# A change to a kernel

A Trainium2 kernel in raw Bass. Each change is traced through the code before it is run; then its result is given, and at the end why.

## The inputs

From the reference program:

~~~python
kernel_name = 'mk_decoder_postln_d1_seqx_r4_d3e54d'
~~~

The reference program's inputs, by name, type and shape:

~~~text
x: float32 [8, 256, 512]
ctx_2048: float32 [8, 256, 512]
L0_attn_Wi: float32 [512, 512]
L0_attn_Wf: float32 [512, 512]
L0_attn_Wg: float32 [512, 512]
L0_attn_w_norm: float32 [512]
L0_attn_Wo: float32 [512, 512]
L0_xattn_w: float32 [512]
L0_xattn_u: float32 [512]
L0_ffn_w_gate_up: float32 [2816, 512]
L0_ffn_w_down: float32 [512, 1408]
~~~

## The kernel

This version passes the check below. Parts that the changes do not touch are left out, as marked.

~~~python
import concourse.bass as bass
from concourse import mybir
from contextlib import ExitStack
F32 = mybir.dt.float32
F32R = mybir.dt.float32r
F16 = mybir.dt.float16
BF16 = mybir.dt.bfloat16
ALU = mybir.AluOpType
ACT = mybir.ActivationFunctionType
AX = mybir.AxisListType
P = 128
BATCHES, T, D, I = 8, 256, 512, 1408
DB = D // P
TB = T // P
IB = I // P
# ... lines 16 to 21 left out
CHUNKS = [(0, 512), (512, 512), (1024, I - 1024)]
NC = len(CHUNKS)
UP_LOADS = 2 * IB // 2
LOADS = UP_LOADS + DB
# ... lines 26 to 31 stand in the diff
    with ctx:
        def sb(name, shape, dt=F32):
            return ctx.enter_context(nc.sbuf_tensor(name, shape, dt))
        def sem(name):
            return ctx.enter_context(nc.semaphore(name))
        def wait(eng, s, value):
            if not isinstance(value, int) or value > 0:
                eng.wait_ge(s, value)
        def wait_apart(eng, s, value):
            eng.wait_ge(consts_ready, 1)
# ... lines 42 to 48 left out
        zero_bias = sb("zero_bias", [P, 1])
# ... lines 50 to 54 left out
        w_col = sb("w_col", [P, DB])
        u_col = sb("u_col", [P, DB])
        decay_col = sb("decay_col", [P, DB])
        past_bias = sb("past_bias", [P, DB])
        now_bias = sb("now_bias", [P, DB])
# ... lines 60 to 68 left out
        x_sb = sb("x_sb", [P, TB, D])
# ... lines 70 to 74 left out
        z1 = inp[:, :, :].rearrange("p (t a) c -> p t (a c)", t=TB)
        msq = sb("msq", [P, TB])
        rms = sb("rms", [P, TB])
# ... lines 78 to 114 left out
        proj_ps = ctx.enter_context(nc.psum_tensor("proj_ps", [P, 2, 512], F32))
        turn_ps = ctx.enter_context(nc.psum_tensor("turn_ps", [P, 1024], F32))
        slot_ps = ctx.enter_context(nc.psum_tensor("slot_ps", [P, 2, 1024], F32))
# ... lines 118 to 138 left out
        halves = list(staging)
        identity_zeroed = sem("identity_zeroed")
        identity_ready = sem("identity_ready")
        consts_ready = sem("consts_ready")
        cols_loaded = sem("cols_loaded")
# ... lines 144 to 146 left out
        ig_low = sem("ig_low")
        wo_low_ready = sem("wo_low_ready")
        biases_ready = sem("biases_ready")
        decay_col_ready = sem("decay_col_ready")
        row_loaded = [sem(f"row_loaded{r}") for r in range(RING)]
        row_max_ready = sem("row_max_ready")
        row_scale_ready = sem("row_scale_ready")
        row_inv_ready = sem("row_inv_ready")
        rows_rounded = sem("rows_rounded")
        rows_turned = sem("rows_turned")
        rows_kept = sem("rows_kept")
        scales_spread = sem("scales_spread")
        scales_kept = sem("scales_kept")
        xT_loaded = sem("xT_loaded")
        x_loaded = sem("x_loaded")
# ... lines 162 to 177 left out
        rms_ready = sem("rms_ready")
        wo_done = sem("wo_done")
        z1_ready = sem("z1_ready")
# ... lines 181 to 186 left out
        k_turned = sem("k_turned")
        e_past_ready = sem("e_past_ready")
        e_now_ready = sem("e_now_ready")
        ev_past_ready = sem("ev_past_ready")
# ... lines 191 to 201 left out
        y_ready = sem("y_ready")
# ... lines 203 to 311 left out
        def _(pe):
# ... lines 313 to 319 left out
            def project(b, k):
                m, half = k // 2, k % 2
                if k == 0:
                    pe.wait_ge(x_high_ready, b + 1)
                    pe.wait_ge(x_low_ready, b + 1)
                if isinstance(b, int) and b == 0:
                    pe.wait_ge(half_high, 2 * m + 2)
                    if m == 0:
                        pe.wait_ge(f_low, 2)
                    else:
                        pe.wait_ge(ig_low, 2 * m)
                if k < 2:
                    wait(pe, z1_ready, b * TB - TB + k + 1)
                else:
                    pe.wait_ge(proj_read, b * PROJ + k - 1)
                for j in range(2):
                    e = slice((half * 2 + j) * P, (half * 2 + j + 1) * P)
                    last = product(proj_ps[:, k % 2, j * T:(j + 1) * T],
                                   [(proj_high[:, m, d, e], proj_low[:, m, d, e],
                                     x_high[:, d, :], x_low[:, d, :]) for d in range(DB)])
                last.then_inc(proj_done, 1)
# ... lines 341 to 387 left out
            def mlp_up(b, par, t, chunks=range(NC)):
                n = b * TB + t
                for c in chunks:
                    at, width = CHUNKS[c]
# ... lines 392 to 394 left out
                    if c == 0:
                        if t == 0:
                            pe.wait_ge(xq_ready, b + 1)
                        if isinstance(n, int) and n == 0:
                            pe.wait_ge(rows_kept, LOADS)
                            pe.wait_ge(scales_kept, SPREADS)
                        wait(pe, hq_ready, n - 1)
                    elif c == 1:
                        wait(pe, down_read, n - 1)
                    else:
                        pe.wait_ge(mlp_read, n * NC + 1)
# ... lines 406 to 413 left out
            def turn_hidden(n, t, chunks):
                s = (t + 1 + NC) % 2
                pe.wait_ge(hid_rounded, n + 1)
                pe.wait_ge(mlp_read, chunks - 1)
# ... lines 418 to 422 left out
            def mlp_down(n, t, chunks):
                s = (t + NC) % 2
                pe.wait_ge(mlp_read, chunks)
                pe.wait_ge(hq_ready, n + 1)
                for i in range(IB):
                    last = nc.tensor.matmul(slot_ps[:, s, 0:D], hqT[:, i, :], w2q[:, i, :],
# ... lines 429 to 436 stand in the diff
                    for a in range(2):
                        for d in range(DB):
# ... lines 439 to 441 left out
                else:
                    for i in range(IB):
                        last = nc.tensor.transpose(slot_16(q % 2, I)[:, i * P:(i + 1) * P],
                                                   low_halves(r[:, i * P:(i + 1) * P]),
# ... lines 446 to 463 stand in the diff
                    project(b + 2, 0)
                    project(b + 2, 1)
                if before:
                    turn_hidden(n - 1, 1, n * NC + NC)
                if stage1:
                    project(b + 2, 2)
# ... lines 470 to 481 stand in the diff
                    sum_squares(b + 2)
                    project_out(b + 2, 1)
                mlp_down(n, 0, n * NC + 2 * NC)
                if stage2:
# ... lines 486 to 492 stand in the diff
            turn_rows(1)
            project(0, 4)
            turn_rows(2)
            project(0, 5)
# ... lines 497 to 502 left out
            project(1, 0)
            turn_rows(7)
            project(1, 1)
            turn_keys(0)
            turn_rows(8)
            project(1, 2)
            turn_rows(9)
# ... lines 510 to 515 stand in the diff
            turn_values(0)
            turn_rows(13)
            project_out(1, 0)
            sum_squares(1)
# ... lines 520 to 527 stand in the diff
                iteration(b, 0)
                iteration(b + 1, 1)
            iteration(BATCHES - 2, 0, stage1=False)
            iteration(BATCHES - 1, 1, stage1=False, stage2=False)
            pe.wait_ge(down_read, TILES - 1)
            turn_hidden(TILES - 1, 1, TILES * NC)
            mlp_down(TILES - 1, 1, TILES * NC)
        @block.scalar
        def _(act):
            def read_projection(b, k):
                m = k // 2
                e = slice(k % 2 * 2, k % 2 * 2 + 2)
                act.wait_ge(proj_done, b * PROJ + k + 1)
                if m == 1:
                    wait(act, x1_ready, b * TB)
                if m == 2:
                    wait(act, sumsq_done, b)
# ... lines 545 to 549 left out
                else:
                    nc.scalar.activation(dst[:, e, :], src, ACT.Silu,
                                         bias=zero_bias[:, :]).then_inc(proj_read, 1)
            def split_x(b):
                act.wait_ge(xT_loaded, b * 16 + 16)
                wait(act, proj_done, b * PROJ)
                nc.scalar.activation(x_high[:, :, :], forget[:, :, :], ACT.Identity,
                                     bias=zero_bias[:, :]).then_inc(x_high_ready, 1)
            def split_states(b):
                act.wait_ge(xg_ready, b + 1)
                wait(act, wo_done, b * TB)
                nc.scalar.activation(xg_high[:, :, :], inp[:, :, :], ACT.Identity,
                                     bias=zero_bias[:, :]).then_inc(xg_high_ready, 1)
            def split_half(k):
                m, half = k
                act.wait_ge(half_loaded[k], 16)
                if m == OUT_PROJ:
                    act.wait_ge(cols_loaded, 48)
                    for j in range(2):
                        e = 2 * half + j
                        last = nc.scalar.activation(wo_high[:, e, :], staging[k][:, j, :],
                                                    ACT.Identity, bias=zero_bias[:, :],
                                                    scale=w_norm_col[:, e:e + 1])
                else:
                    last = nc.scalar.activation(proj_high[:, m, 2 * half:2 * half + 2, :],
                                                staging[k], ACT.Identity, bias=zero_bias[:, :])
                last.then_inc(half_high, 1)
            def square(b):
# ... lines 578 to 599 stand in the diff
                                     bias=zero_bias[:, :]).then_inc(ln_ready, 1)
                act.wait_ge(ln_ready, b + 1)
                nc.scalar.activation(rec[:, :, :], rec[:, :, :], ACT.Exp, bias=zero_bias[:, :],
                                     scale=-1.0).then_inc(rec_ready, 1)
            def read_inputs(b, par):
                act.wait_ge(xq_turned, b + 1)
# ... lines 606 to 614 stand in the diff
                                         scale=x2_scale[:, par, t:t + 1]).then_inc(silu_ready, 1)
            def round_hidden(n, t):
                act.wait_ge(hid_inv_ready, n + 1)
                nc.scalar.activation(hid_buf(t), hid_buf(t), ACT.Identity, bias=round_bias[:, :],
                                     scale=hid_inv[:, t:t + 1]).then_inc(hid_rounded, 1)
            def read_hidden(n, t):
                act.wait_ge(hq_turned, n + 1)
                wait(act, down_done, n)
                nc.scalar.activation(hqT[:, :, :].rearrange("p i t -> p (i t)"),
                                     slot_16((t + 1 + NC) % 2, I), ACT.Identity,
                                     bias=half_bias[:, :]).then_inc(hq_ready, 1)
            def keep_rows(q):
# ... lines 627 to 630 left out
                else:
                    o = (q - UP_LOADS) * P
                    dst = w2q[:, :, o:o + P]
                    src = slot_16(q % 2, I).rearrange("p (i o) -> p i o", i=IB)
                nc.scalar.activation(dst, src, ACT.Identity,
                                     bias=half_bias[:, :]).then_inc(rows_kept, 1)
            def keep_scales(k):
# ... lines 638 to 665 stand in the diff
                    read_projection(b + 2, 4)
# ... lines 667 to 688 stand in the diff
            read_projection(0, 1)
            split_half((OUT_PROJ, 0))
            split_half((OUT_PROJ, 1))
# ... lines 692 to 702 left out
            split_x(1)
            keep_rows(6)
# ... lines 705 to 718 stand in the diff
            keep_rows(11)
# ... lines 720 to 730 stand in the diff
                iteration(b, 0)
                iteration(b + 1, 1)
            iteration(BATCHES - 2, 0, stage1=False)
            iteration(BATCHES - 1, 1, stage1=False, stage2=False)
            round_hidden(TILES - 1, 1)
            read_hidden(TILES - 1, 1)
        @block.gpsimd
        def _(pool):
# ... lines 739 to 743 left out
            def split_half(k):
                m, half = k
                pool.wait_ge(half_high, 2 * m + half + 1)
                d = slice(2 * half, 2 * half + 2)
                nc.gpsimd.tensor_tensor(proj_low[:, m, d, :], staging[k],
                                        proj_high[:, m, d, :].bitcast(F32),
                                        ALU.subtract).then_inc(ig_low, 1)
            def sum_blocks(b):
                pool.wait_ge(sq_ready, b + 1)
                nc.gpsimd.tensor_tensor(sq[:, 0:2, :], sq[:, 0:2, :], sq[:, 2:4, :],
                                        ALU.add).then_inc(sq_pair_ready, 1)
                pool.wait_ge(sq_pair_ready, b + 1)
                nc.gpsimd.tensor_tensor(sq[:, 0, :], sq[:, 0, :], sq[:, 1, :],
                                        ALU.add).then_inc(sq_sum_ready, 1)
# ... lines 758 to 773 left out
            def denominator(b):
                pool.wait_ge(q_ready, b + 1)
                pool.wait_ge(e_now_ready, b + 1)
                nc.gpsimd.tensor_tensor(q_state[:, 0:DB * T], q_state[:, 0:DB * T], flat(e_now),
                                        ALU.add).then_inc(den_summed, 1)
                pool.wait_ge(den_summed, b + 1)
                nc.gpsimd.tensor_tensor(den[:, :, 0], ones[:, 0:DB], ones[:, 0:DB],
                                        ALU.mult).then_inc(den_ready, 1)
            def newton(b):
                pool.wait_ge(rec_ready, b + 1)
                nc.gpsimd.tensor_tensor(den, den, rec[:, :, :],
                                        ALU.mult).then_inc(newton_ready, 1)
            def rstd_2(b):
                pool.wait_ge(ve2_ready, b + 1)
                wait(pool, x2_ready, b * TB)
                nc.gpsimd.tensor_tensor(rstd2[:, :], ve2[:, :], minus_half[:, :],
                                        ALU.pow).then_inc(rstd2_ready, 1)
            def hidden(b, t, chunks=range(NC)):
                n = b * TB + t
                for c in chunks:
                    at, width = CHUNKS[c]
                    pool.wait_ge(silu_ready, n * NC + c + 1)
                    pool.wait_ge(mlp_read, n * NC + c + 1)
                    hid = hid_buf(t)[:, at:at + width]
                    nc.gpsimd.tensor_tensor(hid, hid, gate_buf[:, at:at + width],
                                            ALU.mult).then_inc(hid_ready, 1)
            def residual_3(n, par, t):
                pool.wait_ge(down_read, n + 1)
                nc.gpsimd.tensor_tensor(z3[:, t, :], z3[:, t, :], x2[:, par, t, :],
                                        ALU.add).then_inc(z3_ready, 1)
            def rstd_3(n, t):
                pool.wait_ge(ve3_ready, n + 1)
                wait(pool, y3_ready, n - 1)
# ... lines 807 to 824 stand in the diff
                    sum_blocks(b + 2)
# ... lines 826 to 832 stand in the diff
            nc.gpsimd.memset(ones[:, :], 1.0)
            nc.gpsimd.memset(minus_half[:, :], -0.5)
# ... lines 835 to 838 left out
            nc.gpsimd.memset(zero_bias[:, :], 0.0).then_inc(consts_ready, 1)
# ... lines 840 to 845 left out
            nc.gpsimd.wait_ge(identity_zeroed, 2)
# ... lines 847 to 854 stand in the diff
            rstd_1(0)
# ... lines 856 to 874 left out
        def _(dve):
            def split_half(k):
                m, half = k
                dve.wait_ge(half_high, 2 * m + half + 1)
                d = slice(2 * half, 2 * half + 2)
                if m == OUT_PROJ:
                    for j in range(2):
                        e = 2 * half + j
                        last = nc.vector.scalar_tensor_tensor(
                            wo_low[:, e, :], staging[k][:, j, :], w_norm_col[:, e:e + 1],
                            wo_high[:, e, :].bitcast(F32), ALU.mult, ALU.subtract)
                    last.then_inc(wo_low_ready, 1)
                else:
                    nc.vector.tensor_tensor(proj_low[:, m, d, :], staging[k],
                                            proj_high[:, m, d, :].bitcast(F32),
                                            ALU.subtract).then_inc(f_low, 1)
            def forget_gate(b):
# ... lines 892 to 902 stand in the diff
                nc.vector.tensor_tensor_scan(flat(inp), flat(forget), flat(inp), 0.0, ALU.mult,
                                             ALU.subtract).then_inc(h_ready, 1)
            def gating(b):
                dve.wait_ge(h_ready, b + 1)
                dve.wait_ge(proj_read, b * PROJ + 6)
                nc.vector.tensor_tensor(flat(inp), flat(inp), flat(gate),
                                        ALU.mult).then_inc(xg_ready, 1)
# ... lines 910 to 913 left out
            def mean_square(b):
                dve.wait_ge(sumsq_done, b + 1)
# ... lines 916 to 930 stand in the diff
                    last = nc.vector.bn_stats(stats1[:, t, :], z1[:, t, :])
# ... lines 932 to 937 left out
                wait(dve, rstd1_ready, b)
                nc.vector.tensor_scalar(ve1[:, :], mv1[:, :, 1], EPS, None,
                                        ALU.add).then_inc(ve1_ready, 1)
            def normalise_1(b):
                dve.wait_ge(rstd1_ready, b + 1)
                wait(dve, k_turned, b)
                if isinstance(b, int) and b == 0:
                    dve.wait_ge(ig_low, 4)
                for t in range(TB):
# ... lines 947 to 969 stand in the diff
                                        ALU.add).then_inc(num_summed, 1)
                dve.wait_ge(num_summed, b + 1)
                nc.vector.tensor_copy(num[:, :, 0:1], c_sb[:, :, 0:1]).then_inc(num_ready, 1)
            def divide(b):
                dve.wait_ge(rec_ready, b + 1)
# ... lines 975 to 988 stand in the diff
                last.then_inc(stats2_ready, 1)
                wait_apart(dve, stats2_ready, b + 1)
                for t in range(TB):
                    last = nc.vector.bn_aggr(mv2[:, t, :], stats2[:, t, :])
                last.then_inc(mv2_ready, 1)
                dve.wait_ge(mv2_ready, b + 1)
# ... lines 995 to 1007 stand in the diff
                dve.wait_ge(x2_max_ready, b + 1)
                wait(dve, silu_ready, (b - 1) * TB * NC)
                wait(dve, hid_inv_ready, (b - 1) * TB)
                nc.vector.tensor_scalar(x2_scale[:, par, :], x2_max[:, :], 1.0 / QMAX, QEPS,
# ... lines 1012 to 1017 stand in the diff
                                                   x2_inv[:, t:t + 1], ROUND, ALU.mult, ALU.add)
                last.then_inc(x2_rounded, 1)
            def scale_products(b, t, chunks=range(NC)):
                n = b * TB + t
                for c in chunks:
                    at, width = CHUNKS[c]
                    dve.wait_ge(mlp_done, n * NC + c + 1)
                    if c == 0:
                        if isinstance(n, int) and n == 0:
                            dve.wait_ge(scales_kept, SPREADS)
                        wait(dve, hid_ready, n * NC)
                        wait(dve, hq_turned, n - 1)
                    s = (t + c) % 2
                    nc.vector.tensor_tensor(gate_buf[:, at:at + width], slot_ps[:, s, 0:width],
                                            scale_rows[:, at:at + width],
                                            ALU.mult).then_inc(gate_scaled, 1)
                    nc.vector.tensor_tensor(hid_buf(t)[:, at:at + width],
# ... lines 1035 to 1045 stand in the diff
                dve.wait_ge(hid_raw_ready, n + 1)
                wait(dve, down_read, n - 1)
                nc.vector.tensor_scalar(hid_scale[:, t:t + 1], hid_raw[:, :], 1.0 / QMAX, QEPS,
                                        ALU.mult, ALU.max).then_inc(hid_scale_ready, 1)
                dve.wait_ge(hid_scale_ready, n + 1)
                nc.vector.reciprocal(hid_rec[:, :], hid_scale[:, t:t + 1]).then_inc(hid_rec_ready, 1)
                dve.wait_ge(hid_rec_ready, n + 1)
                wait(dve, hid_rounded, n - 1)
                nc.vector.tensor_scalar(hid_inv[:, t:t + 1], hid_rec[:, :],
                                        x2_scale[:, par, t:t + 1], None,
                                        ALU.mult).then_inc(hid_inv_ready, 1)
            def read_down(n, b, t):
                dve.wait_ge(down_done, n + 1)
                wait(dve, out_stored[t], b * 16)
                s = (t + NC) % 2
                nc.vector.scalar_tensor_tensor(z3[:, t, :], slot_ps[:, s, 0:D],
                                               hid_scale[:, t:t + 1], scale_rows[:, 2 * I:],
                                               ALU.mult, ALU.mult).then_inc(down_read, 1)
            def layer_norm_3(n, t):
# ... lines 1065 to 1069 left out
                wait(dve, rstd3_ready, n - 1)
                nc.vector.tensor_scalar(ve3[:, t:t + 1], mv3[:, t, 1:2], EPS, None,
                                        ALU.add).then_inc(ve3_ready, 1)
            def normalise_3(n, t):
                dve.wait_ge(rstd3_ready, n + 1)
                nc.vector.tensor_scalar(y3[:, t, :], z3[:, t, :], mv3[:, t, 0:1],
                                        rstd3[:, t:t + 1], ALU.subtract,
                                        ALU.mult).then_inc(y3_ready, 1)
            def round_rows(q):
# ... lines 1079 to 1089 left out
                nc.vector.tensor_scalar(row_scale[:, cols], row_max[:, cols], 1.0 / QMAX, QEPS,
                                        ALU.mult, ALU.max).then_inc(row_scale_ready, 1)
                dve.wait_ge(row_scale_ready, q + 1)
# ... lines 1093 to 1095 left out
                for a in range(n):
                    c = cols.start + a
# ... lines 1098 to 1187 stand in the diff
            iteration(0, 0, before=False)
            iteration(1, 1)
            with dve.Fori(2, BATCHES - 2, 2) as b:
                iteration(b, 0)
# ... lines 1192 to 1197 stand in the diff
            read_down(TILES - 1, BATCHES - 1, 1)
            layer_norm_3(TILES - 1, 1)
# ... lines 1200 to 1238 left out
~~~

## The check

Each version is built for the chip and then run in the instruction-level simulator with its race detector on. The run must end, and the outputs must be finite and agree with the reference within bounds. A version can fail by a data race, a semaphore race, a deadlock, NaN or inf, wrong values, a read of memory that it has not written, or a refusal by the build. The simulator fills memory that was never written with NaN and refuses most reads of bytes that still belong to an earlier tile.

## Change 1, to the kernel above

~~~diff
--- before.py
+++ after.py
@@ -26,6 +26,7 @@
 RING = 3
 ROWS = 2 * IB + DB
 SPREADS = (ROWS + 3) // 4
+EARLY_SPREADS = UP_LOADS // 2
 PROJ = 6
 def decoder_layer(nc, xT, x, cT, wfT, wiT, wgT, w_norm, woT, w, u, w_gate_up, w_down, out):
     ctx = ExitStack()
@@ -429,8 +430,12 @@
                                             start=(i == 0), stop=(i == IB - 1))
                 last.then_inc(down_done, 1)
             def turn_rows(q):
+                if q == 0:
+                    pe.wait_ge(identity_ready, 1)
                 pe.wait_ge(rows_rounded, q + 1)
                 wait(pe, rows_kept, q - 1)
+                if q >= UP_LOADS:
+                    pe.wait_ge(scales_kept, EARLY_SPREADS)
                 r = ring[:, q % RING, :]
                 if q < UP_LOADS:
                     o = slot_16(q % 2, 2 * D).rearrange("p (d a o) -> p d a o", d=DB, a=2)
@@ -446,18 +451,22 @@
                                                    identity16[:, :])
                 last.then_inc(rows_turned, 1)
             def spread_scales(k):
-                s = (LOADS + k) % 2
-                pe.wait_ge(rows_kept, LOADS)
+                if k < EARLY_SPREADS:
+                    pe.wait_ge(row_scale_ready, 2 * k + 2)
+                else:
+                    pe.wait_ge(rows_kept, LOADS)
                 wait(pe, scales_kept, k - 1)
                 for j in range(min(4, ROWS - 4 * k)):
                     r = 4 * k + j
-                    last = nc.tensor.matmul(slot_ps[:, s, j * P:(j + 1) * P],
+                    last = nc.tensor.matmul(slot_ps[:, k % 2, 512 + j * P:512 + (j + 1) * P],
                                             row_scale[:, r:r + 1].to_broadcast([P, P]),
                                             identity[:, :], start=True, stop=True)
                 last.then_inc(scales_spread, 1)
             def iteration(b, par, stage1=True, stage2=True, before=True):
                 n = b * TB
-                mlp_up(b, par, 0)
+                mlp_up(b, par, 0, [0])
+                mlp_up(b, par, 0, [1])
+                mlp_up(b, par, 0, [2])
                 if stage2:
                     turn_keys(b + 1)
                 if stage1:
@@ -470,12 +479,14 @@
                 if before:
                     mlp_down(n - 1, 1, n * NC + NC)
                 if stage1:
-                    for k in range(3, PROJ):
-                        project(b + 2, k)
+                    project(b + 2, 3)
+                    project(b + 2, 4)
+                    project(b + 2, 5)
                 mlp_up(b, par, 1, [0])
                 if stage2:
                     turn_values(b + 1)
-                mlp_up(b, par, 1, [1, 2])
+                mlp_up(b, par, 1, [1])
+                mlp_up(b, par, 1, [2])
                 turn_hidden(n, 0, n * NC + 2 * NC)
                 if stage1:
                     project_out(b + 2, 0)
@@ -486,7 +497,6 @@
                     turn_inputs(b + 1)
             project(0, 0)
             project(0, 1)
-            pe.wait_ge(identity_ready, 1)
             project(0, 2)
             turn_rows(0)
             project(0, 3)
@@ -510,6 +520,8 @@
             project(1, 3)
             turn_rows(10)
             project(1, 4)
+            for q in range(0, 5):
+                spread_scales(q)
             turn_rows(11)
             project(1, 5)
             turn_rows(12)
@@ -520,8 +532,8 @@
             project_out(1, 1)
             turn_rows(14)
             turn_inputs(0)
-            for k in range(SPREADS):
-                spread_scales(k)
+            for q in range(5, 7):
+                spread_scales(q)
             iteration(0, 0, before=False)
             iteration(1, 1)
             with pe.Fori(2, BATCHES - 2, 2) as b:
@@ -578,22 +590,27 @@
                 act.wait_ge(xg_ready, b + 1)
                 nc.scalar.activation(sq[:, :, :], inp[:, :, :], ACT.Square,
                                      bias=zero_bias[:, :]).then_inc(sq_ready, 1)
-            def exp_keys(b):
-                nc.scalar.preload_act_table_set("natural_log_exp_and_others")
+            def exp_past(b):
                 act.wait_ge(k_turned, b + 1)
                 wait(act, y_ready, b)
                 if isinstance(b, int) and b == 0:
                     act.wait_ge(ig_low, 4)
+                    act.wait_ge(biases_ready, 2)
                 for c in range(DB):
                     last = nc.scalar.activation(e_past[:, c, :], turn_feat[:, c, :], ACT.Exp,
                                                 bias=past_bias[:, c:c + 1])
                 last.then_inc(e_past_ready, 1)
+            def exp_now(b):
+                act.wait_ge(k_turned, b + 1)
+                wait(act, y_ready, b)
+                if isinstance(b, int) and b == 0:
+                    act.wait_ge(ig_low, 4)
+                    act.wait_ge(biases_ready, 2)
                 for c in range(DB):
                     last = nc.scalar.activation(e_now[:, c, :], turn_feat[:, c, :], ACT.Exp,
                                                 bias=now_bias[:, c:c + 1])
                 last.then_inc(e_now_ready, 1)
             def reciprocal(b):
-                nc.scalar.preload_act_table_set("natural_log_exp_and_others")
                 act.wait_ge(den_ready, b + 1)
                 act.wait_ge(ev_now_ready, b + 1)
                 nc.scalar.activation(rec[:, :, :], den[:, :, :], ACT.Ln,
@@ -606,9 +623,10 @@
                 wait(act, mlp_done, (b - 1) * TB * NC)
                 nc.scalar.activation(xqT[:, par, :, :], turn_16, ACT.Identity,
                                      bias=half_bias[:, :]).then_inc(xq_ready, 1)
-            def silu(b, par, t):
+            def silu(b, par, t, chunks=range(NC)):
                 n = b * TB + t
-                for c, (at, width) in enumerate(CHUNKS):
+                for c in chunks:
+                    at, width = CHUNKS[c]
                     act.wait_ge(gate_scaled, n * NC + c + 1)
                     g = gate_buf[:, at:at + width]
                     nc.scalar.activation(g, g, ACT.Silu, bias=zero_bias[:, :],
@@ -638,28 +656,42 @@
                 n = min(4, ROWS - 4 * k) * P
                 act.wait_ge(scales_spread, k + 1)
                 nc.scalar.activation(scale_rows[:, 4 * k * P:4 * k * P + n],
-                                     slot_ps[:, (LOADS + k) % 2, 0:n], ACT.Identity,
+                                     slot_ps[:, k % 2, 512:512 + n], ACT.Identity,
                                      bias=zero_bias[:, :]).then_inc(scales_kept, 1)
+            def decay():
+                act.wait_ge(cols_loaded, 48)
+                nc.scalar.activation(decay_col[:, :], w_col[:, :], ACT.Exp,
+                                     bias=zero_bias[:, :]).then_inc(decay_col_ready, 1)
+            def exp_tables():
+                nc.scalar.preload_act_table_set("natural_log_exp_and_others")
+            def silu_tables():
+                nc.scalar.preload_act_table_set("silu_and_others")
             def iteration(b, par, stage1=True, stage2=True, before=True):
+                n = b * TB
                 if stage1:
                     split_x(b + 2)
-                silu(b, par, 0)
+                silu(b, par, 0, [0])
+                silu(b, par, 0, [1])
+                silu(b, par, 0, [2])
                 if before:
-                    round_hidden(b * TB - 1, 1)
+                    round_hidden(n - 1, 1)
                 if stage2:
-                    exp_keys(b + 1)
-                silu_tables()
+                    exp_tables()
+                    exp_past(b + 1)
+                    exp_now(b + 1)
+                    silu_tables()
                 if stage1:
                     read_projection(b + 2, 0)
                     read_projection(b + 2, 1)
                 if before:
-                    read_hidden(b * TB - 1, 1)
+                    read_hidden(n - 1, 1)
                 if stage1:
                     read_projection(b + 2, 2)
-                round_hidden(b * TB, 0)
+                round_hidden(n, 0)
                 if stage1:
                     read_projection(b + 2, 3)
                 if stage2:
+                    exp_tables()
                     reciprocal(b + 1)
                     silu_tables()
                 if stage1:
@@ -667,22 +699,21 @@
                     read_projection(b + 2, 5)
                     split_states(b + 2)
                     square(b + 2)
-                silu(b, par, 1)
-                read_hidden(b * TB, 0)
+                silu(b, par, 1, [0])
+                silu(b, par, 1, [1])
+                silu(b, par, 1, [2])
+                read_hidden(n, 0)
                 if stage2:
                     read_inputs(b + 1, 1 - par)
-            def silu_tables():
-                nc.scalar.preload_act_table_set("silu_and_others")
             act.wait_ge(consts_ready, 1)
             split_x(0)
             split_half((0, 0))
             split_half((0, 1))
-            act.wait_ge(cols_loaded, 48)
-            nc.scalar.activation(decay_col[:, :], w_col[:, :], ACT.Exp,
-                                 bias=zero_bias[:, :]).then_inc(decay_col_ready, 1)
-            silu_tables()
+            exp_tables()
+            decay()
             split_half((1, 0))
             split_half((1, 1))
+            silu_tables()
             read_projection(0, 0)
             split_half((2, 0))
             split_half((2, 1))
@@ -705,14 +736,18 @@
             read_projection(1, 0)
             keep_rows(7)
             read_projection(1, 1)
-            act.wait_ge(biases_ready, 2)
-            exp_keys(0)
+            exp_tables()
+            exp_past(0)
+            exp_now(0)
             keep_rows(8)
             silu_tables()
             read_projection(1, 2)
             keep_rows(9)
             read_projection(1, 3)
             keep_rows(10)
+            for q in range(0, 5):
+                keep_scales(q)
+            exp_tables()
             reciprocal(0)
             silu_tables()
             read_projection(1, 4)
@@ -720,11 +755,11 @@
             read_projection(1, 5)
             split_states(1)
             square(1)
-            for q in range(12, LOADS):
+            for q in range(12, 15):
                 keep_rows(q)
             read_inputs(0, 0)
-            for k in range(SPREADS):
-                keep_scales(k)
+            for q in range(5, 7):
+                keep_scales(q)
             iteration(0, 0, before=False)
             iteration(1, 1)
             with act.Fori(2, BATCHES - 2, 2) as b:
@@ -807,18 +842,21 @@
                 nc.gpsimd.tensor_tensor(rstd3[:, t:t + 1], ve3[:, t:t + 1], minus_half[:, 0:1],
                                         ALU.pow).then_inc(rstd3_ready, 1)
             def iteration(b, par, stage1=True, stage2=True, before=True):
+                n = b * TB
                 if stage1:
                     split_x(b + 2)
-                hidden(b, 0)
+                hidden(b, 0, [0])
+                hidden(b, 0, [1])
+                hidden(b, 0, [2])
                 if before:
-                    residual_3(b * TB - 2, 1 - par, 0)
-                    rstd_3(b * TB - 2, 0)
+                    residual_3(n - 2, 1 - par, 0)
+                    rstd_3(n - 2, 0)
                 if stage2:
                     past_values(b + 1)
                     denominator(b + 1)
                 if before:
-                    residual_3(b * TB - 1, 1 - par, 1)
-                    rstd_3(b * TB - 1, 1)
+                    residual_3(n - 1, 1 - par, 1)
+                    rstd_3(n - 1, 1)
                 if stage2:
                     newton(b + 1)
                 if stage1:
@@ -826,7 +864,8 @@
                 hidden(b, 1, [0])
                 if stage2:
                     rstd_2(b + 1)
-                hidden(b, 1, [1, 2])
+                hidden(b, 1, [1])
+                hidden(b, 1, [2])
                 if stage1:
                     rms_scale(b + 2)
                     rstd_1(b + 2)
@@ -847,8 +886,10 @@
             nc.gpsimd.tensor_copy(identity16[:, :], identity[:, :]).then_inc(identity_ready, 1)
             pool.wait_ge(consts_ready, 1)
             split_x(0)
-            for k in halves[2:6]:
-                split_half(k)
+            split_half((1, 0))
+            split_half((1, 1))
+            split_half((2, 0))
+            split_half((2, 1))
             sum_blocks(0)
             rms_scale(0)
             split_x(1)
@@ -892,11 +933,12 @@
                 dve.wait_ge(proj_read, b * PROJ + 2)
                 nc.vector.tensor_scalar(flat(forget), flat(forget), 0.5, 0.5, ALU.mult,
                                         ALU.add).then_inc(forget_ready, 1)
-            def recurrence(b):
+            def weigh_inputs(b):
                 dve.wait_ge(forget_ready, b + 1)
                 dve.wait_ge(proj_read, b * PROJ + 4)
                 nc.vector.scalar_tensor_tensor(flat(inp), flat(forget), 1.0, flat(inp),
                                                ALU.subtract, ALU.mult).then_inc(inp_ready, 1)
+            def recurrence(b):
                 dve.wait_ge(inp_ready, b + 1)
                 nc.vector.memset(forget[:, :, 0:1], 0.0).then_inc(forget_cut, 1)
                 dve.wait_ge(forget_cut, b + 1)
@@ -916,15 +958,14 @@
                 wait(dve, rms_ready, b)
                 nc.vector.tensor_scalar(msq[:, :], sumsq_ps, 1.0 / D, EPS, ALU.mult,
                                         ALU.add).then_inc(msq_ready, 1)
-            def residual_1(b):
-                for t in range(TB):
-                    dve.wait_ge(wo_done, b * TB + t + 1)
-                    if t == 0:
-                        dve.wait_ge(rms_ready, b + 1)
-                        dve.wait_ge(x_loaded, b * 16 + 16)
-                    nc.vector.scalar_tensor_tensor(z1[:, t, :], proj_ps[:, t, :], rms[:, t:t + 1],
-                                                   x_sb[:, t, :], ALU.mult,
-                                                   ALU.add).then_inc(z1_ready, 1)
+            def residual_1(b, t):
+                dve.wait_ge(wo_done, b * TB + t + 1)
+                if t == 0:
+                    dve.wait_ge(rms_ready, b + 1)
+                    dve.wait_ge(x_loaded, b * 16 + 16)
+                nc.vector.scalar_tensor_tensor(z1[:, t, :], proj_ps[:, t, :], rms[:, t:t + 1],
+                                               x_sb[:, t, :], ALU.mult,
+                                               ALU.add).then_inc(z1_ready, 1)
             def layer_norm_1(b):
                 for t in range(TB):
                     dve.wait_ge(z1_ready, b * TB + t + 1)
@@ -947,23 +988,32 @@
                     nc.vector.tensor_scalar(x1[:, t, :], z1[:, t, :], mv1[:, t, 0:1],
                                             rstd1[:, t:t + 1], ALU.subtract,
                                             ALU.mult).then_inc(x1_ready, 1)
-            def states(b):
+            def now_values(b):
                 dve.wait_ge(e_now_ready, b + 1)
                 dve.wait_ge(c_loaded, b * 16 + 16)
                 wait(dve, xq_turned, b)
                 nc.vector.tensor_tensor(flat(num), flat(e_now), flat(c_sb),
                                         ALU.mult).then_inc(ev_now_ready, 1)
+            def sum_weights(b):
+                if isinstance(b, int) and b == 0:
+                    dve.wait_ge(decay_col_ready, 1)
                 dve.wait_ge(ev_past_ready, b + 1)
                 for c in range(DB):
                     last = nc.vector.tensor_tensor_scan(
                         e_past[:, c, :], decay_col[:, c:c + 1].to_broadcast([P, T]),
                         e_past[:, c, :], 0.0, ALU.mult, ALU.add)
                 last.then_inc(q_ready, 1)
+            def sum_values(b):
+                if isinstance(b, int) and b == 0:
+                    dve.wait_ge(decay_col_ready, 1)
+                    dve.wait_ge(consts_ready, 1)
+                dve.wait_ge(ev_past_ready, b + 1)
                 for c in range(DB):
                     last = nc.vector.tensor_tensor_scan(
                         ev_past[:, c, :], decay_col[:, c:c + 1].to_broadcast([P, T]),
                         ev_past[:, c, :], 0.0, ALU.mult, ALU.add)
                 last.then_inc(p_ready, 1)
+            def numerator(b):
                 dve.wait_ge(p_ready, b + 1)
                 dve.wait_ge(ev_now_ready, b + 1)
                 nc.vector.tensor_tensor(flat(num), p_state[:, 0:DB * T], flat(num),
@@ -975,14 +1025,16 @@
                 dve.wait_ge(num_ready, b + 1)
                 nc.vector.tensor_tensor(flat(num), flat(num), flat(rec),
                                         ALU.mult).then_inc(y0_ready, 1)
+            def refine(b):
                 dve.wait_ge(y0_ready, b + 1)
                 dve.wait_ge(newton_ready, b + 1)
                 nc.vector.scalar_tensor_tensor(flat(num), q_state[:, 0:DB * T], 2.0, flat(num), ALU.subtract,
                                                ALU.mult).then_inc(y_ready, 1)
-            def layer_norm_2(b):
+            def residual_2(b):
                 dve.wait_ge(y_turned, b + 1)
                 nc.vector.tensor_tensor(z2, x1[:, :, :], turn_tok,
                                         ALU.subtract).then_inc(z2_ready, 1)
+            def layer_norm_2(b):
                 dve.wait_ge(z2_ready, b + 1)
                 for t in range(TB):
                     last = nc.vector.bn_stats(stats2[:, t, :], z2[:, t, :])
@@ -995,13 +1047,14 @@
                 wait(dve, rstd2_ready, b)
                 nc.vector.tensor_scalar(ve2[:, :], mv2[:, :, 1], EPS, None,
                                         ALU.add).then_inc(ve2_ready, 1)
-            def quantise_2(b, par):
+            def normalise_2(b, par):
                 dve.wait_ge(rstd2_ready, b + 1)
                 wait(dve, z3_ready, (b - 1) * TB)
                 for t in range(TB):
                     nc.vector.tensor_scalar(x2[:, par, t, :], z2[:, t, :], mv2[:, t, 0:1],
                                             rstd2[:, t:t + 1], ALU.subtract,
                                             ALU.mult).then_inc(x2_ready, 1)
+            def scale_2(b, par):
                 dve.wait_ge(x2_ready, b * TB + TB)
                 nc.vector.tensor_reduce(x2_max[:, :], x2[:, par, :, :], AX.X, ALU.max,
                                         apply_absolute_value=True).then_inc(x2_max_ready, 1)
@@ -1012,6 +1065,7 @@
                                         ALU.mult, ALU.max).then_inc(x2_scale_ready, 1)
                 dve.wait_ge(x2_scale_ready, b + 1)
                 nc.vector.reciprocal(x2_inv[:, :], x2_scale[:, par, :]).then_inc(x2_inv_ready, 1)
+            def round_2(b, par):
                 dve.wait_ge(x2_inv_ready, b + 1)
                 for t in range(TB):
                     last = nc.vector.tensor_scalar(z2[:, t, :], x2[:, par, t, :],
@@ -1035,11 +1089,13 @@
                                             slot_ps[:, s, 512:512 + width],
                                             scale_rows[:, I + at:I + at + width],
                                             ALU.mult).then_inc(mlp_read, 1)
-            def hidden_scale(b, par, t):
+            def hidden_max(b, t):
                 n = b * TB + t
                 dve.wait_ge(hid_ready, n * NC + NC)
                 nc.vector.tensor_reduce(hid_max[:, :], hid_buf(t), AX.X, ALU.max,
                                         apply_absolute_value=True).then_inc(hid_max_ready, 1)
+            def hidden_scale(b, par, t):
+                n = b * TB + t
                 dve.wait_ge(hid_max_ready, n + 1)
                 nc.vector.tensor_scalar(hid_raw[:, :], hid_max[:, :], x2_scale[:, par, t:t + 1],
                                         None, ALU.mult).then_inc(hid_raw_ready, 1)
@@ -1098,90 +1154,113 @@
                     last = nc.vector.tensor_scalar(rows[:, a, :], rows[:, a, :],
                                                    row_inv[:, c:c + 1], ROUND, ALU.mult, ALU.add)
                 last.then_inc(rows_rounded, 1)
+            def biases():
+                dve.wait_ge(cols_loaded, 48)
+                nc.vector.tensor_scalar(past_bias[:, :], u_col[:, :], 0.0, -1.0, ALU.max,
+                                        ALU.mult).then_inc(biases_ready, 1)
+                nc.vector.tensor_scalar(now_bias[:, :], u_col[:, :], 0.0, None,
+                                        ALU.min).then_inc(biases_ready, 1)
             def iteration(b, par, stage1=True, stage2=True, before=True):
                 n = b * TB
                 scale_products(b, 0, [0])
                 if before:
+                    hidden_max(b - 1, 1)
                     hidden_scale(b - 1, 1 - par, 1)
-                scale_products(b, 0, [1, 2])
+                scale_products(b, 0, [1])
+                scale_products(b, 0, [2])
                 if before:
                     layer_norm_3(n - 2, 0)
+                hidden_max(b, 0)
                 hidden_scale(b, par, 0)
                 if before:
                     normalise_3(n - 2, 0)
                 if stage2:
-                    states(b + 1)
+                    now_values(b + 1)
+                    sum_weights(b + 1)
+                    sum_values(b + 1)
+                    numerator(b + 1)
                 if before:
                     read_down(n - 1, b - 1, 1)
                 if stage1:
                     forget_gate(b + 2)
+                    weigh_inputs(b + 2)
                     recurrence(b + 2)
                 if before:
                     layer_norm_3(n - 1, 1)
                 if stage2:
                     divide(b + 1)
+                    refine(b + 1)
                 if stage1:
                     gating(b + 2)
                 scale_products(b, 1, [0])
                 if stage1:
                     split_states(b + 2)
                 if stage2:
+                    residual_2(b + 1)
                     layer_norm_2(b + 1)
-                scale_products(b, 1, [1, 2])
+                scale_products(b, 1, [1])
+                scale_products(b, 1, [2])
                 if before:
                     normalise_3(n - 1, 1)
                 if stage1:
                     mean_square(b + 2)
                 if stage2:
-                    quantise_2(b + 1, 1 - par)
-                if stage1:
-                    residual_1(b + 2)
+                    normalise_2(b + 1, 1 - par)
+                    scale_2(b + 1, 1 - par)
+                    round_2(b + 1, 1 - par)
+                if stage1:
+                    residual_1(b + 2, 0)
+                    residual_1(b + 2, 1)
                     layer_norm_1(b + 2)
                 read_down(n, b, 0)
                 if stage1:
                     normalise_1(b + 2)
             split_half((0, 0))
             split_half((0, 1))
-            dve.wait_ge(cols_loaded, 48)
-            nc.vector.tensor_scalar(past_bias[:, :], u_col[:, :], 0.0, -1.0, ALU.max,
-                                    ALU.mult).then_inc(biases_ready, 1)
-            nc.vector.tensor_scalar(now_bias[:, :], u_col[:, :], 0.0, None,
-                                    ALU.min).then_inc(biases_ready, 1)
-            for q in range(3):
+            biases()
+            for q in range(0, 3):
                 round_rows(q)
             split_half((OUT_PROJ, 0))
             split_half((OUT_PROJ, 1))
             round_rows(3)
             forget_gate(0)
+            weigh_inputs(0)
             recurrence(0)
             round_rows(4)
             gating(0)
             split_states(0)
             round_rows(5)
             mean_square(0)
-            residual_1(0)
+            residual_1(0, 0)
+            residual_1(0, 1)
             layer_norm_1(0)
             normalise_1(0)
-            round_rows(6)
-            round_rows(7)
-            round_rows(8)
-            dve.wait_ge(decay_col_ready, 1)
-            dve.wait_ge(consts_ready, 1)
-            states(0)
-            round_rows(9)
-            round_rows(10)
+            for q in range(6, 9):
+                round_rows(q)
+            now_values(0)
+            sum_weights(0)
+            sum_values(0)
+            numerator(0)
+            for q in range(9, 11):
+                round_rows(q)
             forget_gate(1)
+            weigh_inputs(1)
             recurrence(1)
             divide(0)
-            round_rows(11)
-            round_rows(12)
+            refine(0)
+            for q in range(11, 13):
+                round_rows(q)
             gating(1)
             split_states(1)
+            residual_2(0)
             layer_norm_2(0)
             round_rows(13)
             mean_square(1)
-            quantise_2(0, 0)
-            residual_1(1)
+            normalise_2(0, 0)
+            scale_2(0, 0)
+            round_2(0, 0)
+            residual_1(1, 0)
+            residual_1(1, 1)
             layer_norm_1(1)
             normalise_1(1)
             round_rows(14)
@@ -1192,6 +1271,7 @@
                 iteration(b + 1, 1)
             iteration(BATCHES - 2, 0, stage1=False)
             iteration(BATCHES - 1, 1, stage1=False, stage2=False)
+            hidden_max(BATCHES - 1, 1)
             hidden_scale(BATCHES - 1, 1, 1)
             layer_norm_3(TILES - 2, 0)
             normalise_3(TILES - 2, 0)
~~~

### Trace

1. Hunks in order.
- `EARLY_SPREADS` is a new constant.
- PE `turn_rows`: an `identity_ready` wait at q 0 and a `scales_kept` wait for q >= `UP_LOADS`. The loose `identity_ready` wait goes.
- PE `spread_scales`: new waits, and a new place in `slot_ps`, columns 512.. of slot k % 2. Five calls move before `turn_rows(11)`.
- PE `iteration`: loops unrolled.
- ACT: `exp_keys` is split, table preloads move out, `silu` takes chunks, `keep_scales` moves, and `decay` becomes a function.
- Pool: `hidden` is unrolled, `n` is named, and `halves[2:6]` is written out.
- DVE: `recurrence`, `residual_1`, `states`, `divide`, `layer_norm_2`, `quantise_2` and `hidden_scale` are split. `biases` becomes a function.

2. Constants. `IB` = 11, so `UP_LOADS` = 11, `LOADS` = 15, `ROWS` = 26, `SPREADS` = 29 // 4 = 7 and `EARLY_SPREADS` = 5. The calls `range(0, 5)` and `range(5, 7)` make 7 on PE and 7 on ACT. `range(12, 15)` equals `range(12, LOADS)`.

3. Does an early spread read `row_scale` before it is written? Spread k reads columns 4k to 4k+3. 26 columns over 11 up loads and 4 down loads means two columns per up load and one per down load. Spread 0 needs loads 0 and 1 and waits for `row_scale_ready` 2. Spread 2 needs loads 4 and 5 and waits for 6. Spread 4 needs loads 8 and 9 and waits for 10. Each `round_rows(q)` adds one, attached to the write. Spreads 5 and 6 read columns 20 to 25, from loads 10 to 14. They wait for `rows_kept` 15, which follows every `rows_turned`, every `rows_rounded` and hence every scale. DVE's later writes go to other columns. The reads are covered.

4. PSUM banks. `slot_ps` is two slots of 1024 fp32, so four banks of 2 KiB. A spread writes columns 512 to 1023 of its slot, exactly the second bank. An up load uses `slot_16(q % 2, 2 * D)`, which is 1024 fp16 or 2048 bytes, the first bank. So `keep_rows(10)` reading slot 0's first bank does not touch spread 0's bank. The Trainium skill's PSUM page makes bank × quadrant the unit of collision, and these are different banks. It also says a start clears bits, not data, over the bank. The four products of one spread use disjoint columns, each with `start=True` and no later accumulation, so their data survives.

5. Down loads use `slot_16(q % 2, I)`, 2816 bytes, reaching 768 bytes into the second bank. Can `turn_rows(11)`, on slot 1, overwrite spread 1 or 3 before ACT reads it? Line `pe.wait_ge(scales_kept, EARLY_SPREADS)` asks for 5, so all early spreads are read. The same wait covers `turn_rows(12)` on slot 0 and spreads 0, 2 and 4.

6. Spread against spread. k=2 reuses slot 0 and waits for `scales_kept` 1, which is spread 0 read. k=3 waits for 2, k=4 for 3. k=5 on slot 1 waits for 4, spread 3 read, and `rows_kept` 15 frees the down-load data. k=6 waits for 5, spread 4 read. `keep_scales` reads `slot_ps[:, k % 2, 512:512 + n]`. For k=6, n = 2 * 128 = 256, matching the two products written.

7. Do the new waits form a cycle? PE reaches spread 0 after `project(1, 4)`, which needs `proj_read` 1*6 + 3 = 9. ACT has issued `read_projection(1, 3)`, the tenth, before `keep_scales(0)`. `turn_rows(10)` needs `rows_rounded` 11, and DVE runs `round_rows(10)` before `forget_gate(1)`. Spread 4 needs `row_scale_ready` 10, already reached. ACT then passes `keep_scales(4)` and goes to `reciprocal(0)`. `turn_rows(11)` also needs `rows_rounded` 12, which DVE gives after `divide(0)` and `refine(0)`. Those need `rec_ready` from ACT and `newton_ready` from Pool, and ACT is not behind PE's `turn_rows(11)` at that point. No cycle.

8. Does `scale_rows`, now written earlier, share bytes with something alive? Its declaration is left out. The copies of the projection halves are finished by then: DVE split the output projection before `round_rows(3)`, PE had `rows_rounded` 11, and ACT waited for `ig_low` 4 in `exp_past(0)`. Only an alias with the ring would matter, and no printed line shows one. `sumsq_ps` is also undeclared here. Its first read, `mean_square(0)`, precedes `round_rows(6)` and so precedes `rows_rounded` 11 and spread 0. `mean_square(1)` precedes `round_rows(14)`, hence spread 5.

9. The identity wait. `project(0, 2)` uses `proj_high` and `x_high`, not `identity`. `turn_rows(0)` now waits before its first transpose, and later users follow on the same queue. `identity_ready` is on the copy into `identity16`, issued after `identity` is built, as before.

10. The first MLP product. `mlp_up(0, 0, 0, [0])` still carries `rows_kept` 15 and `scales_kept` 7. Splitting into `[0]`, `[1]`, `[2]` gives the same c order, so counts such as `mlp_read, n * NC + 1` keep their meaning. DVE's `scale_products` keeps its wait for `SPREADS`.

11. ACT tables. A function missing from the active set would give garbage if no table load were placed before it; the compiler normally puts one before every activation that needs it. `exp_tables()` stands before `decay`, before both `exp_past(0)` and `reciprocal(0)`, and inside `iteration` before each pair. `natural_log_exp_and_others` holds both exp and ln, as the Trainium skill's ScalarE page says. `silu_tables()` now follows `split_half((1, 1))`, still before `read_projection(0, 0)`. The halves use Identity, which every set has. With `stage2=False` no exp runs, so silu tables remain from the previous iteration. At the `Fori` back edge the set is silu on both sides.

12. `exp_keys` split. Both halves wait for `k_turned` and `y_ready`. The moved `biases_ready` 2 sits under `b == 0` in both, and the first call is `exp_past(0)`. `decay_col_ready` moves into `sum_weights(0)`, before the first scan. `consts_ready` moves into `sum_values(0)`, before `numerator(0)` reads `p_state`. `now_values(0)` needs only `e_now_ready` and `c_loaded`, which it has.

13. DVE splits, call by call. `weigh_inputs` follows `forget_gate` for b 0, 1 and in `iteration`. `residual_1` is called with t 0 then 1, and t=0 keeps `rms_ready` and `x_loaded`. `refine` follows `divide`, and `residual_2` precedes `layer_norm_2`. `normalise_2`, `scale_2`, `round_2` run in the old order. `hidden_max` precedes each `hidden_scale`: (b-1, 1), (b, 0) and the tail (7, 1). Increments per batch are unchanged, so the `Fori` from 2 to 6 sees the same totals.

14. Pool. The four `split_half` calls give `ig_low` 4 in the order `project` expects, 2 for m=1 and 4 for m=2. The order inside `staging` is left out, but ACT issues these halves in that same order. `n = b * TB` leaves the indices as they were.

15. Weighing. The riskiest new access is the spread into the second bank while row transposes go on. It is closed by `pe.wait_ge(scales_kept, EARLY_SPREADS)` and `pe.wait_ge(row_scale_ready, 2 * k + 2)`. The residual doubt is the unseen placement of `scale_rows`. The forecast is that the version passes.

Verdict before the run: it passes the check (chance of passing: 91 in 100).

### Result

The version passed the check.

## Why change 1 passed

A near version failed with a data race:

~~~text
PsumBankConflict: PSUM bank conflict (core 0): Activation READ(slot_ps) and the earlier PE WRITE(slot_ps) both use PSUM bank 5, partitions 0-31, and nothing orders them: the earlier instruction is PE instruction #497 and engine Activation is only synchronized with PE instructions through #488.
Prior Instruction I-752 :  PE Matmult wait:S[row_scale_ready]>=2 out=[dt.float32@slot_ps_set+512:[[2048, 128], [1, 128]]] in=[dt.float32@identity_set:[[128, 128], [1, 128]], dt.float32@row_scale_set:[[26, 128], [0, 128]]] start_tensor_calc=True stop_tensor_calc=True tile_size=(128, 128) tile_position=(0, 0) 
[cut]
~~~

From that version to this one:

~~~diff
--- before.py
+++ after.py
@@ -27,4 +27,5 @@
 ROWS = 2 * IB + DB
 SPREADS = (ROWS + 3) // 4
+EARLY_SPREADS = UP_LOADS // 2
 PROJ = 6
 def decoder_layer(nc, xT, x, cT, wfT, wiT, wgT, w_norm, woT, w, u, w_gate_up, w_down, out):
@@ -434,4 +435,6 @@
                 pe.wait_ge(rows_rounded, q + 1)
                 wait(pe, rows_kept, q - 1)
+                if q >= UP_LOADS:
+                    pe.wait_ge(scales_kept, EARLY_SPREADS)
                 r = ring[:, q % RING, :]
                 if q < UP_LOADS:
@@ -449,7 +452,8 @@
                 last.then_inc(rows_turned, 1)
             def spread_scales(k):
-                last_row = min(4 * k + 4, ROWS) - 1
-                pe.wait_ge(row_scale_ready,
-                           last_row // 2 + 1 if last_row < 2 * IB else last_row - IB + 1)
+                if k < EARLY_SPREADS:
+                    pe.wait_ge(row_scale_ready, 2 * k + 2)
+                else:
+                    pe.wait_ge(rows_kept, LOADS)
                 wait(pe, scales_kept, k - 1)
                 for j in range(min(4, ROWS - 4 * k)):
@@ -517,4 +521,6 @@
             turn_rows(10)
             project(1, 4)
+            for q in range(0, 5):
+                spread_scales(q)
             turn_rows(11)
             project(1, 5)
@@ -527,5 +533,5 @@
             turn_rows(14)
             turn_inputs(0)
-            for q in range(0, 7):
+            for q in range(5, 7):
                 spread_scales(q)
             iteration(0, 0, before=False)
@@ -740,4 +746,6 @@
             read_projection(1, 3)
             keep_rows(10)
+            for q in range(0, 5):
+                keep_scales(q)
             exp_tables()
             reciprocal(0)
@@ -751,5 +759,5 @@
                 keep_rows(q)
             read_inputs(0, 0)
-            for q in range(0, 7):
+            for q in range(5, 7):
                 keep_scales(q)
             iteration(0, 0, before=False)
@@ -1264,4 +1272,5 @@
             iteration(BATCHES - 2, 0, stage1=False)
             iteration(BATCHES - 1, 1, stage1=False, stage2=False)
+            hidden_max(BATCHES - 1, 1)
             hidden_scale(BATCHES - 1, 1, 1)
             layer_norm_3(TILES - 2, 0)
~~~

The weak place is the second bank of each `slot_ps` slot. Up loads stay in the first bank (2048 bytes). A down load takes 2816 bytes, 768 of them in the second bank, where the spreads write.

The near version ran all seven spreads after `turn_rows(14)` and waited only for `row_scale_ready`, plus `scales_kept` between spreads. Its message names a PE write at `slot_ps_set+512` that waits for `row_scale_ready` 2, so spread 0, in bank 5, slot 0. The unordered Activation read is likely `keep_rows(14)`: it reads the same slot, while `turn_rows(14)` already waited for `rows_kept` 13.

Here spreads 0 to 4 run before any down load. `pe.wait_ge(scales_kept, EARLY_SPREADS)` then holds `turn_rows(11)` and later ones until all five are read. Spreads 5 and 6 come after the down loads and keep `pe.wait_ge(rows_kept, LOADS)`, which is 15.

The rule that two engines' accesses to one bank and quadrant need an order comes from the message and from the Trainium skill's PSUM page.

The near version also lacked the tail call `hidden_max(BATCHES - 1, 1)`. By the code, `hidden_scale` would then wait for the 16th `hid_max_ready` when only 15 come (not run that far).

On a chip. No chip run of this version is shown, and a pass in the simulator leaves that open.

The trace in hindsight. The forecast was right. Steps 4 to 6 decided it: first bank against second bank, 2816 − 2048 = 768 bytes, `scales_kept` 5 before the down loads, and `rows_kept` 15 before spreads 5 and 6. The recount of loads, columns and waits agrees. Step 15 names only the `scales_kept` and `row_scale_ready` waits as closing the risk; the `rows_kept` wait of step 6 is what spreads 5 and 6 need, and `row_scale_ready` alone is what failed in the near version. Step 8 rested on left-out declarations: its "Only an alias with the ring would matter" is a guess that the printed lines cannot confirm. Step 9's build of `identity` and step 14's order of `staging` are also unseen. The pass settles these doubts for the simulator. Step 13 rightly found the tail `hidden_max` at (7, 1).

To carry over. When PSUM writes are moved among uses of a shared slot, compute each user's byte extent in banks, including a tile that spills into the next bank. Then check that a wait on the reader's count, or one that implies it, separates them in both directions; a wait for the input data that does not also show the reader done does not free the bank.
